# A change to a kernel

A Trainium2 kernel in Tile for eight cores. Each change is traced through the code before it is run; then its result is given, and at the end why.

## The reference

~~~python
import numpy as np
import jax
import jax.numpy as jnp
def _softmax(x, axis=-1):
    return jax.nn.softmax(x, axis=axis)
def _gelu(x):
    return jax.nn.gelu(x, approximate=True)
def _silu(x):
    return jax.nn.silu(x)
def _sigmoid(x):
    return jax.nn.sigmoid(x)
def _layernorm(x, axis=-1, eps=1e-05):
    m = jnp.mean(x, axis=axis, keepdims=True)
    v = jnp.var(x, axis=axis, keepdims=True)
    return (x - m) / jnp.sqrt(v + eps)
def _scatter_add(tgt, idx, src, axis=0):
    return tgt.at[idx].add(src)
def _segment_sum(src, seg, n):
    return jax.ops.segment_sum(src, seg, n)
kernel_name = 'mk_macaron_d1_jaxref_r4_767e16'
def setup_float32(seed: int=0):
    np.random.seed(seed)
    _w = jnp.asarray
    def _L0_attn_setup():
        import jax, jax.numpy as jnp
        import numpy as np
        EMBED = 256
        HEADS = 16
        key = jax.random.key(0)
        ks = jax.random.split(key, 6)
        N, S = (1, 1024)
        half = EMBED // 2
        x = jax.random.normal(ks[0], (N, S, EMBED), dtype=jnp.float32)
        Wq = jax.random.normal(ks[1], (half, half), dtype=jnp.float32) * 0.02
        Wk = jax.random.normal(ks[2], (half, half), dtype=jnp.float32) * 0.02
        Wv = jax.random.normal(ks[3], (half, half), dtype=jnp.float32) * 0.02
        Wo = jax.random.normal(ks[4], (EMBED, half), dtype=jnp.float32) * 0.02
        bo = jnp.zeros((EMBED,), dtype=jnp.float32)
        return {'x': x, 'Wq': Wq, 'Wk': Wk, 'Wv': Wv, 'Wo': Wo, 'bo': bo}
    _L0_attn_in = _L0_attn_setup()
    def _L0_ffn_setup():
        import jax, jax.numpy as jnp
        import numpy as np
        B, N, D = (4, 512, 256)
        SPARSITY = 0.01
        key = jax.random.key(0)
        k1, k2, k3 = jax.random.split(key, 3)
        x = jax.random.normal(k1, (B, N, D), dtype=jnp.float32)
        spatial = jax.random.normal(k2, (D, D), dtype=jnp.float32) * 0.02
        freq = jnp.fft.fft(spatial, axis=-1)
        k = int(D * SPARSITY)
        mag = jnp.abs(freq)
        kth = jax.lax.top_k(mag, k)[0][:, -1:]
        w_sparse = jnp.where(mag >= kth, freq, 0.0 + 0j)
        bias = jax.random.normal(k3, (D,), dtype=jnp.float32) * 0.01
        return {'x': x, 'w_freq_real': jnp.real(w_sparse).astype(jnp.float32), 'w_freq_imag': jnp.imag(w_sparse).astype(jnp.float32), 'bias': bias}
    _L0_ffn_in = _L0_ffn_setup()
    _d = {'L0_attn_x': _L0_attn_in['x'], 'L0_attn_Wq': _L0_attn_in['Wq'], 'L0_attn_Wk': _L0_attn_in['Wk'], 'L0_attn_Wv': _L0_attn_in['Wv'], 'L0_attn_Wo': _L0_attn_in['Wo'], 'L0_attn_bo': _L0_attn_in['bo'], 'L0_ffn_w_freq_real': _L0_ffn_in['w_freq_real'], 'L0_ffn_w_freq_imag': _L0_ffn_in['w_freq_imag'], 'L0_ffn_bias': _L0_ffn_in['bias']}
    _x0 = _d['L0_attn_x']
    _d['L0_attn_x'] = jax.random.normal(jax.random.fold_in(jax.random.key(0), 1), (8, 512, 256), dtype=_x0.dtype)
    del _x0
    return _d
def reference_float32(L0_attn_x, L0_attn_Wq, L0_attn_Wk, L0_attn_Wv, L0_attn_Wo, L0_attn_bo, L0_ffn_w_freq_real, L0_ffn_w_freq_imag, L0_ffn_bias):
    def _L0_attn_ref(x, Wq, Wk, Wv, Wo, bo):
        import jax, jax.numpy as jnp
        import numpy as np
        EMBED = 256
        HEADS = 16
        N, S, E = x.shape
        H = HEADS
        Dh = E // 2 // H
        scale = float(E // H) ** 0.5
        left = x[..., :E // 2]
        q = (left @ Wq.T).reshape(N, S, H, Dh)
        k = (left @ Wk.T).reshape(N, S, H, Dh)
        v = (left @ Wv.T).reshape(N, S, H, Dh)
        energy = jnp.einsum('nqhd,nkhd->nqkh', q, k)
        att = jax.nn.softmax(energy / scale, axis=2)
        out = jnp.einsum('nqkh,nkhd->nqhd', att, v)
        out = out.reshape(N, S, E // 2)
        return out @ Wo.T + bo
    def _L0_ffn_ref(x, w_freq_real, w_freq_imag, bias):
        import jax, jax.numpy as jnp
        import numpy as np
        B, N, D = (4, 512, 256)
        SPARSITY = 0.01
        w = jax.lax.complex(w_freq_real, w_freq_imag)
        x_freq = jnp.fft.fft(x, axis=-1)
        y_freq = jnp.einsum('bnd,do->bno', x_freq, w)
        y = jnp.real(jnp.fft.ifft(y_freq, axis=-1))
        return y + bias
    x = L0_attn_x
    x = x + 0.5 * _L0_ffn_ref(_layernorm(x, axis=-1), L0_ffn_w_freq_real, L0_ffn_w_freq_imag, L0_ffn_bias)
    x = x + _L0_attn_ref(_layernorm(x, axis=-1), L0_attn_Wq, L0_attn_Wk, L0_attn_Wv, L0_attn_Wo, L0_attn_bo)
    x = x + 0.5 * _L0_ffn_ref(_layernorm(x, axis=-1), L0_ffn_w_freq_real, L0_ffn_w_freq_imag, L0_ffn_bias)
    return x
_drawn_inputs = setup_float32
def setup_float32(seed=0):
    import zlib
    import numpy as np
    out = dict(_drawn_inputs(seed))
    spreads = {'L0_attn_bo': (0.0, 0.1)}
    factors = {'L0_attn_Wq': 8.0,
     'L0_attn_Wk': 8.0,
     'L0_attn_Wv': 8.0,
     'L0_attn_Wo': 8.0,
     'L0_ffn_bias': 6.884}
    for name, (base, spread) in spreads.items():
        noise = np.random.default_rng([zlib.crc32(name.encode()), seed]).standard_normal(out[name].shape)
        drawn = base * np.exp(spread * noise) if base else spread * noise
        out[name] = jnp.asarray(drawn.astype(out[name].dtype))
    for name, factor in factors.items():
        out[name] = (out[name] * factor).astype(out[name].dtype)
    return out
def setup_inputs():
    return {k: jnp.asarray(v).astype(jnp.bfloat16) for k, v in setup_float32(0).items()}
def reference(**inputs):
    out = reference_float32(**{k: v.astype(jnp.float32) for k, v in inputs.items()})
    return jax.tree.map(lambda v: v.astype(jnp.bfloat16), out)
~~~

## The kernel

This version passes the check below.

~~~python
import numpy as np
import ml_dtypes
import concourse.bass as bass
import concourse.tile as tile
from concourse import mybir
BF = mybir.dt.bfloat16
F32 = mybir.dt.float32
ALU = mybir.AluOpType
ACTF = mybir.ActivationFunctionType
PSUM = bass.MemoryType.PSUM
S, D, HD = 512, 256, 128
EPS = 1e-5
BANK = 2048
SAFE_LO, SAFE_HI = 2.0**-90, 2.0**90
def input_shard_spec():
    return {"L0_attn_x": (("core_a", "core_b", "hbm"), None, None)}
def _dft_table():
    n = np.arange(256)
    th = 2.0 * np.pi * ((n[:128, None] * n[None, :]) % 256) / 256.0
    c, s = np.cos(th), np.sin(th)
    cz = c.copy()
    cz[0] = 0.0
    (ce, co), (se, so), (ze, zo) = ((m[:, 0::2], m[:, 1::2]) for m in (c, s, cz))
    return np.concatenate([ce, se, -ce, co, so, -co, -so, ze, zo], axis=1).astype(ml_dtypes.bfloat16)
def _small_table():
    p = np.arange(128)
    diags = [np.diag(((p % 32) // 8 == j).astype(np.float64)) for j in range(4)]
    rows = np.zeros((128, 256))
    rows[0, :] = 0.5
    rows[1, 128:] = 1.0
    first = np.zeros((128, 256))
    first[0, :] = 1.0
    return np.concatenate([np.eye(128), rows, first] + diags, axis=1).astype(ml_dtypes.bfloat16)
def kernel(tc, ins, outs):
    nc = tc.nc
    x_in, out = ins["L0_attn_x"], outs[0]
    dft = nc.inline_tensor(_dft_table(), "dft_table")
    small = nc.inline_tensor(_small_table(), "small_table")
    head_rows = nc.inline_tensor(np.repeat(np.eye(16), 8, axis=0).astype(np.float32), "head_rows")
    groups = [list(range(8))]
    ET = mybir.EngineType
    with (
        tc.sbuf_pool(name="const", bufs=1) as cp,
        tc.sbuf_pool(name="work", bufs=1) as wp,
        tc.sbuf_pool(name="ptiles", bufs=12) as pp,
        tc.sbuf_pool(name="tail", bufs=2) as tp,
        tc.sbuf_pool(name="exact", bufs=1) as xp,
        tc.tile_pool(name="psum", bufs=1, space=PSUM) as ps,
        tc.manual_schedule(engines={ET.PE, ET.Activation, ET.DVE, ET.Pool}),
    ):
        def bank(name, b, shape, dtype=F32):
            return ps.tile(shape, dtype, name=name, offset=b * BANK)
        nc.scalar.preload_act_table_set("natural_log_exp_and_others")
        cs = cp.tile([128, 9, 128], BF, name="cs")
        w = [cp.tile([128, 2, D], BF, name=f"w{i}") for i in range(2)]
        xs = [cp.tile([128, 2, D], BF, name=f"xs{h}") for h in range(2)]
        sm = cp.tile([128, 1152], BF, name="sm")
        rows = cp.tile([128, D], BF, name="rows")
        warm = cp.tile([128, 512], BF, name="warm")
        nc.vector.memset(warm[:], 0.0)
        nc.vector.memset(rows[:], 0.0)
        xv = x_in[0].rearrange("(t p) d -> p t d", p=128)
        dfv = dft.rearrange("p (b c) -> p b c", c=128)
        nc.sync.dma_start(out=w[0][:], in_=ins["L0_ffn_w_freq_real"].rearrange("(t p) o -> p t o", p=128))
        nc.scalar.dma_start(out=w[1][:], in_=ins["L0_ffn_w_freq_imag"].rearrange("(t p) o -> p t o", p=128))
        nc.sync.dma_start(out=cs[:, 0:3, :], in_=dfv[:, 0:3, :])
        nc.scalar.dma_start(out=cs[:, 3:6, :], in_=dfv[:, 3:6, :])
        nc.scalar.dma_start(out=xs[0][:], in_=xv[:, 0:2, :])
        nc.sync.dma_start(out=sm[:, 0:640], in_=small[:, 0:640])
        nc.scalar.dma_start(out=xs[1][:], in_=xv[:, 2:4, :])
        nc.sync.dma_start(out=cs[:, 6:9, :], in_=dfv[:, 6:9, :])
        nc.gpsimd.dma_start(out=rows[0:1, :], in_=ins["L0_ffn_bias"][None, :])
        nc.gpsimd.dma_start(out=rows[1:2, :], in_=ins["L0_attn_bo"][None, :])
        wqkv = cp.tile([128, 3, HD], BF, name="wqkv")
        for i, n in enumerate(["L0_attn_Wq", "L0_attn_Wk", "L0_attn_Wv"]):
            nc.gpsimd.dma_start(out=wqkv[:, i, :], in_=ins[n][:, :])
        bo_c = cp.tile([128, 2], BF, name="bo_c")
        nc.gpsimd.dma_start(out=bo_c[:], in_=ins["L0_attn_bo"].rearrange("(t p) -> p t", p=128))
        nc.sync.dma_start(out=sm[:, 640:1152], in_=small[:, 640:1152])
        wo = cp.tile([128, 2, HD], BF, name="wo")
        nc.sync.dma_start(out=wo[:], in_=ins["L0_attn_Wo"].rearrange("(t p) h -> p t h", p=128))
        bias_b = cp.tile([128, D], BF, name="bias_b")
        nc.sync.dma_start(out=bias_b[:], in_=ins["L0_ffn_bias"][None, :].to_broadcast((128, D)))
        ident = sm[:, 0:128]
        selectors = (sm[:, 128:256], sm[:, 256:384])
        first_row = sm[:, 384:640]
        diags = sm[:, 640:1152]
        eps_t = cp.tile([128, 1], F32, name="eps_t")
        nc.vector.memset(eps_t[:], EPS)
        nhalf = cp.tile([128, 2], F32, name="nhalf")
        nc.vector.memset(nhalf[:], -0.5)
        off = cp.tile([128, 128], BF, name="off")
        off_last = cp.tile([128, 64], BF, name="off_last")
        ones = cp.tile([128, 64], BF, name="ones")
        nc.vector.memset(ones[:], 1.0)
        mean = cp.tile([128, 128], BF, name="mean")
        nc.vector.memset(mean[:], 1.0 / 256)
        rowc = cp.tile([128, D], BF, name="rowc")
        nc.vector.memset(rowc[:], 0.0)
        vm = [cp.tile([128, 4, 2, HD], BF, name=f"vm{i}") for i in range(2)]
        om = cp.tile([128, 4, HD], BF, name="om")
        for i in range(2):
            nc.gpsimd.memset(vm[i][:], 0.0)
        nc.gpsimd.memset(om[:], 0.0)
        for j in range(4):
            nc.gpsimd.memset(om[:, j, :].rearrange("p (c e) -> p c e", e=32)[:, :, 8 * j : 8 * j + 8], 1.0)
        hb = cp.tile([128, D], F32, name="hb")
        z1 = [wp.tile([128, D], BF, name=f"z1_{t}") for t in range(4)]
        z1t = [wp.tile([128, 2, 256], BF, name=f"z1t{h}") for h in range(2)]
        mm_w = [wp.tile([128, D], BF, name=f"mm_w{i}") for i in range(2)]
        womat = wp.tile([128, 2 * D], BF, name="womat")
        wqm = wp.tile([128, 512], BF, name="wqm")
        wkvt = wp.tile([128, 2, HD], BF, name="wkvt")
        mmc = [wp.tile([128, D], BF, name=f"mmc{i}") for i in range(2)]
        fold = [[wp.tile([128, D], BF, name=f"fold{i}{e}") for e in range(2)] for i in range(2)]
        xc = [wp.tile([128, D], BF, name=f"xc{t}") for t in range(4)]
        sq = [wp.tile([128, 2, 128], BF, name=f"sq{t}") for t in range(2)] + [wp.tile([128, 2, 256], BF, name="sq2")]
        rsb = [wp.tile([128, n], F32, name=f"rsb{i}") for i, n in enumerate((128, 128, 256))]
        bo_f = cp.tile([128, 2], F32, name="bo_f")
        nm1 = [wp.tile([128, 2], F32, name=f"nm1_{h}") for h in range(2)]
        xtb = [wp.tile([128, 2, 256], BF, name=f"xtb{h}") for h in range(2)]
        ones_f = cp.tile([128, 128], F32, name="ones_f")
        nc.gpsimd.memset(ones_f[:], 1.0)
        ve2 = wp.tile([128, 2], F32, name="ve2")
        rs2 = wp.tile([128, 2], F32, name="rs2")
        diag2 = [wp.tile([128, 128], F32, name=f"diag2{n}") for n in range(2)]
        negm = wp.tile([1, 1], F32, name="negm")
        junk0 = wp.tile([1, D], BF, name="junk0")
        at = [wp.tile([128, 512], BF, name=f"at{i}") for i in range(2)]
        x1ct = wp.tile([128, 2, S], BF, name="x1ct")
        z2t = [wp.tile([128, n], BF, name=f"z2t_{i}") for i, n in enumerate((128, 128, 256))]
        kt_s = [wp.tile([128, n], BF, name=f"kt_{i}") for i, n in enumerate((128, 128, 256))]
        qm = [wp.tile([128, 4, 128], BF, name=f"qm{b}") for b in range(4)]
        mv1 = [wp.tile([128, 2, 2], F32, name=f"mv1_{h}") for h in range(2)]
        rs1 = [wp.tile([128, 2], F32, name=f"rs1_{h}") for h in range(2)]
        def z2t_of(t):
            return z2t[t][:] if t < 2 else z2t[2][:, (t - 2) * 128 : (t - 1) * 128]
        def k_of(t):
            return kt_s[t][:] if t < 2 else kt_s[2][:, (t - 2) * 128 : (t - 1) * 128]
        def rstd(dst, var, on_act=True):
            if on_act:
                nc.scalar.activation(dst, var, ACTF.Ln, bias=eps_t[0 : dst.shape[0], :])
                nc.scalar.activation(dst, dst, ACTF.Exp, scale=-0.5)
            else:
                nc.gpsimd.tensor_scalar(out=dst, in0=var, scalar1=EPS, scalar2=1.0, op0=ALU.add, op1=ALU.mult)
                nc.gpsimd.tensor_tensor(out=dst, in0=dst, in1=nhalf[0 : dst.shape[0], 0 : dst.shape[1]], op=ALU.pow)
        def stats(dst, src, name):
            st = wp.tile([128, 6], F32, name=name)
            nc.vector.bn_stats(out=st[:], in_=src)
            return lambda: nc.vector.bn_aggr(out=dst, in_=st[:])
        def xhat(t):
            h, n = divmod(t, 2)
            nc.vector.tensor_scalar(
                out=z1[t][:], in0=xs[h][:, n, :], scalar1=mv1[h][:, n, 0:1], scalar2=rs1[h][:, n : n + 1],
                op0=ALU.subtract, op1=ALU.mult,
            )
        def mm(out_, lhsT, rhs, start, stop, **kw):
            nc.tensor.matmul(out_, lhsT=lhsT, rhs=rhs, start=start, stop=stop, skip_group_check=True, **kw)
        wps = bank("wps", 7, [128, 512])
        for _ in range(6):
            mm(wps[:], warm[:, 0:128], warm[:], True, True)
        for i in range(2):
            nc.vector.memset(w[i][0:1, 0, :], 0.0)
            for e, op in enumerate((ALU.add, ALU.subtract)):
                nc.vector.tensor_tensor(out=fold[i][e][:], in0=w[i][:, 0, :], in1=w[i][:, 1, :], op=op)
        nc.scalar.activation(junk0[:], rows[0:1, :], ACTF.Copy, scale=-1.0 / 256, accum_out=negm[:])
        nc.scalar.activation(rowc[0:1, :], rows[0:1, :], ACTF.Identity, bias=negm[:])
        pa = [bank(f"pa{i}", i, [128, 2, 256]) for i in range(2)]
        for e in range(2):
            for ot in range(2):
                mm(pa[ot][:, e, :], fold[0][e][:, ot * 128 : ot * 128 + 128], cs[:, 3 * e : 3 * e + 2, :], e == 0, False)
        for ot in range(2):
            for e in range(2):
                mm(
                    pa[ot][:, e, :], fold[1][e][:, ot * 128 : ot * 128 + 128], cs[:, 3 * e + 1 : 3 * e + 3, :],
                    False, True,
                )
        def heat(n, b, name):
            ph = bank(name, b, [128, 512])
            for _ in range(n):
                mm(ph[:], warm[:, 0:128], warm[:], True, True)
        heat(2, 2, "ph0")
        def ln1_stats(h):
            return [stats(mv1[h][:, n, :], xs[h][:, n, :], f"st1_{2 * h + n}") for n in range(2)]
        def ln1_aggr(h, ag):
            ag[0]()
            ag[1]()
            nc.vector.tensor_scalar(out=nm1[h][:], in0=mv1[h][:, :, 0], scalar1=-1.0, scalar2=None, op0=ALU.mult)
        def xcentred(t):
            h, n = divmod(t, 2)
            nc.gpsimd.tensor_scalar(
                out=xc[t][:], in0=xs[h][:, n, :], scalar1=nm1[h][:, n : n + 1], scalar2=1.0, op0=ALU.add, op1=ALU.mult
            )
        ln1_aggr(0, ln1_stats(0))
        xcentred(0)
        xcentred(1)
        nc.gpsimd.tensor_copy(out=bo_f[:], in_=bo_c[:])
        natural = [
            (at[ot][:].rearrange("p (c m t) -> p t c m", c=2, t=2), pa[ot][:].rearrange("p t (c m) -> p t c m", c=2))
            for ot in range(2)
        ]
        nc.scalar.copy(out=natural[0][0], in_=natural[0][1])
        rstd(rs1[0][:], mv1[0][:, :, 1])
        nc.vector.tensor_copy(out=natural[1][0], in_=natural[1][1])
        xhat(0)
        xhat(1)
        ag = ln1_stats(1)
        def x1_pre(t, dst, with_bo, start, q0=0, qn=128):
            h, n = divmod(t, 2)
            mm(dst, ident[:, q0 : q0 + qn], xs[h][:, n, :], start, False)
            mm(dst, selectors[with_bo][:, 0:qn], rows[:], False, False)
        def x1_main(t, dst, stop, q0=0, qn=128):
            h, n = divmod(t, 2)
            for dt in range(2):
                mm(dst, z1t[h][:, dt, n * 128 + q0 : n * 128 + q0 + qn], mm_w[dt][:], False, stop and dt == 1)
        def z1_transpose(h):
            pt = bank(f"pt{h}", 3, [128, 4, 128], BF)
            for n in range(2):
                for dt in range(2):
                    nc.tensor.transpose(pt[:, 2 * dt + n, :], z1[2 * h + n][:, dt * 128 : dt * 128 + 128], ident)
            return [
                (z1t[h][:, :, n * 128 : n * 128 + 128], pt[:].rearrange("p (d n) f -> p n d f", d=2)[:, n])
                for n in range(2)
            ]
        pm = [bank(f"pm{i}", 4 + i, [128, D]) for i in range(2)]
        rhs2 = {(0, 0): cs[:, 7:9, :], (0, 1): cs[:, 1:5:3, :], (1, 0): cs[:, 0:6:5, :], (1, 1): cs[:, 1:7:5, :]}
        for n, (ot, ri) in enumerate([(0, 1), (0, 0), (1, 0), (1, 1)]):
            for jt in range(2):
                lo = ri * 256 + jt * 128
                mm(pm[jt][:], at[ot][:, lo : lo + 128], rhs2[ot, ri], n == 0, n == 3)
        z1c = z1_transpose(0)
        def m_evac(dst, jt, on_act):
            o_ = dst[jt][:].rearrange("p (m t) -> p t m", t=2)
            i_ = pm[jt][:].rearrange("p (t m) -> p t m", t=2)
            if on_act:
                nc.scalar.mul(out=o_, in_=i_, mul=0.5 / 256)
            else:
                nc.vector.tensor_scalar(out=o_, in0=i_, scalar1=0.5 / 256, scalar2=None, op0=ALU.mult)
        m_evac(mmc, 0, True)
        m_evac(mmc, 1, False)
        nc.scalar.copy(out=z1c[0][0], in_=z1c[0][1])
        nc.vector.tensor_copy(out=z1c[1][0], in_=z1c[1][1])
        pwq = bank("pwq", 2, [128, 512])
        mm(pwq[:], wqkv[:, 0, :], diags, True, True)
        pw = bank("pw", 7, [128, 256], BF)
        for i in range(2):
            nc.tensor.transpose(pw[:, i * 128 : i * 128 + 128], wqkv[:, 1 + i, :], ident)
        ln1_aggr(1, ag)
        rstd(rs1[1][:], mv1[1][:, :, 1], False)
        xcentred(2)
        xcentred(3)
        nc.vector.tensor_copy(out=wqm[:], in_=pwq[:])
        nc.vector.tensor_copy(out=wkvt[:], in_=pw[:].rearrange("p (a b) -> p a b", a=2))
        xt = {}
        def xt_part(i, b, pre=True, main=True):
            tiles = [(0,), (1,), (2, 3)][i]
            h, cn = tiles[0] // 2, 128 * len(tiles)
            c0 = tiles[0] % 2 * 128
            if pre:
                xt[i] = bank(f"xt{i}", b, [128, 2, cn])
            for dt in range(2 if pre else 0):
                mm(xt[i][:, dt, :], rowc[:, dt * 128 : dt * 128 + 128], sm[:, 128 : 128 + cn], dt == 0, False)
                for m, t in enumerate(tiles):
                    mm(xt[i][:, dt, m * 128 : m * 128 + 128], xc[t][:, dt * 128 : dt * 128 + 128], ident, False, False)
            for dt in range(2 if main else 0):
                for kt in range(2):
                    mm(
                        xt[i][:, dt, :], mmc[kt][:, dt * 128 : dt * 128 + 128], z1t[h][:, kt, c0 : c0 + cn],
                        False, kt == 1,
                    )
        def square(i):
            nc.scalar.activation(sq[i][:], xt[i][:], ACTF.Square)
        def variance(i, b):
            pv = bank(f"pvar{i}", b, [128, rsb[i].shape[1]])
            for dt in range(2):
                mm(pv[:], mean[:], sq[i][:, dt, :], dt == 0, dt == 1)
            rstd(rsb[i][:], pv[:])
        def z2_of(i):
            nc.vector.tensor_tensor(out=z2t[i][:], in0=xt[i][:, 0, :], in1=rsb[i][:], op=ALU.mult)
        def keep(i):
            h, cn = i // 2, xt[i].shape[2]
            c0 = 128 if i == 1 else 0
            nc.vector.tensor_copy(out=xtb[h][:, :, c0 : c0 + cn], in_=xt[i][:])
        xt_part(0, 6)
        square(0)
        for jt in range(2):
            mm(pm[jt][:], at[0][:, jt * 128 : jt * 128 + 128], first_row, False, True)
        m_evac(mm_w, 0, True)
        variance(0, 0)
        xhat(2)
        xhat(3)
        z2_of(0)
        keep(0)
        m_evac(mm_w, 1, True)
        xt_part(1, 7)
        square(1)
        z1c = z1_transpose(1)
        pq = [bank(f"pq0_{i}", 1 + i, [128, 2, 128]) for i in range(2)]
        pk = bank("pk0", 0, [128, 128])
        for i in range(2):
            for j in range(2):
                jj = 2 * i + j
                mm(pq[i][:, j, :], wqm[:, jj * 128 : jj * 128 + 128], z2t[0][:], j == 0, True)
            if i == 0:
                mm(pk[:], wkvt[:, 0, :], z2t[0][:], True, True)
        nc.vector.tensor_copy(out=qm[0][:, 0:2, :], in_=pq[0][:])
        nc.scalar.copy(out=qm[0][:, 2:4, :], in_=pq[1][:])
        nc.vector.tensor_copy(out=kt_s[0][:], in_=pk[:])
        for o_, i_ in z1c:
            nc.vector.tensor_copy(out=o_, in_=i_)
        variance(1, 5)
        xt_part(2, 4, main=False)
        z2_of(1)
        keep(1)
        blocks = [(0, 128), (128, 128), (256, 128), (448, 64), (384, 64)]
        units = []
        for b, tiles in [(0, (0, 1)), (1, (0, 1)), (0, (2, 3)), (1, (2, 3)), (2, (0, 1, 2, 3)), (3, (0, 1))]:
            units += [(b, [k], ip, b * 128, 128) for k in tiles for ip in range(2)]
        units += [(b, [2, 3], ip, *blocks[b]) for b in (3, 4) for ip in range(2)]
        slots = [0, 1, 0, 1] + [(2, 0, 1)[i % 3] for i in range(len(units))]
        pts = {}
        def emit_e(u):
            if u >= len(units):
                return
            b, kts, ip, q0, qn = units[u]
            e = bank(f"e{u}", 2 * slots[u], [128, 2, 512])
            for n, kt in enumerate(kts):
                for a in range(2):
                    rsl = slice(32 * (2 * ip + a), 32 * (2 * ip + a) + 32)
                    mm(
                        e[:, a, n * 4 * qn : (n + 1) * 4 * qn].rearrange("p (j q) -> p j q", j=4), k_of(kt)[rsl, :],
                        qm[q0 // 128][rsl, :, q0 % 128 : q0 % 128 + qn], n == 0, True,
                    )
            p = pp.tile([128, 2, 512], BF, name="p", tag="p")
            pieces = len(kts) if u == len(units) - 1 else 1
            for c in range(pieces):
                csl = slice(c * 512 // pieces, (c + 1) * 512 // pieces)
                nc.scalar.activation(p[:, :, csl], e[:, :, csl], ACTF.Exp, scale=0.25)
            pts[u] = p
        def emit_av(us, od, pieces=(0, 1)):
            b, kts, _, q0, qn = units[us[0]]
            c0 = q0 % 128
            for n, kt in enumerate(kts):
                if n not in pieces:
                    continue
                for j in range(4):
                    for kind in range(2):
                        for u in us:
                            ip = units[u][2]
                            for a in range(2):
                                csl = slice(32 * (2 * ip + a), 32 * (2 * ip + a) + 32)
                                lhsT = vm[kt // 2][:, j, kt % 2, csl] if kind == 0 else om[:, j, csl]
                                lo = (n * 4 + j) * qn
                                mm(
                                    od[csl, kind, c0 : c0 + qn], lhsT, pts[u][:, a, lo : lo + qn],
                                    b > 1 and kt == 0 and j == 0 and kind == 0, True, tile_position=(0, csl.start),
                                )
        def busy(od, n, start=False):
            for _ in range(n):
                mm(od, warm[:, 0:128], warm[:, 0:256], start, True)
        emit_e(0)
        emit_e(1)
        pk = bank("pk1", 7, [128, 128])
        mm(pk[:], wkvt[:, 0, :], z2t[1][:], True, True)
        nc.vector.tensor_copy(out=kt_s[1][:], in_=pk[:])
        xt_part(2, 4, pre=False)
        keep(2)
        nc.vector.tensor_tensor(out=sq[2][:], in0=xtb[1][:], in1=xtb[1][:], op=ALU.mult)
        def values(i, b):
            pv = bank(f"pv{i}", b, [128, 2, HD])
            for t in range(2):
                mm(pv[:, t, :], z2t_of(2 * i + t), wkvt[:, 1, :], t == 0, True)
            for j in range(4):
                nc.vector.tensor_copy(
                    out=vm[i][:, j, :, :].rearrange("p t (c e) -> p (t c) e", e=32)[:, :, 8 * j : 8 * j + 8],
                    in_=pv[:].rearrange("p t (c e) -> p (t c) e", e=32)[:, :, 8 * j : 8 * j + 8],
                )
        def with_bo(h):
            for dt in range(2):
                nc.gpsimd.tensor_scalar(
                    out=x1ct[:, dt, h * 256 : h * 256 + 256], in0=xtb[h][:, dt, :], scalar1=bo_f[:, dt : dt + 1],
                    scalar2=1.0, op0=ALU.add, op1=ALU.mult,
                )
        def queries(b, bk):
            pq_ = bank(f"pq{b}", bk, [128, 4, 128])
            for j in range(4):
                mm(pq_[:, j, :], wqm[:, j * 128 : j * 128 + 128], z2t_of(b), j == 0, True)
            nc.vector.tensor_copy(out=qm[b][:], in_=pq_[:])
        emit_e(2)
        queries(1, 6)
        heat(1, 7, "ph2")
        emit_e(3)
        def second_half_3():
            pv = bank("pvar2", 7, [128, 2])
            for n in range(2):
                for dt in range(2):
                    mm(
                        pv[:, n : n + 1], sq[2][:, dt, n * 128 : n * 128 + 128], mean[:, 0:1],
                        n == 0 and dt == 0, dt == 1,
                    )
            nc.vector.tensor_scalar(out=ve2[:], in0=pv[:], scalar1=EPS, scalar2=None, op0=ALU.add)
            nc.gpsimd.tensor_tensor(out=rs2[:], in0=ve2[:], in1=nhalf[:], op=ALU.pow)
        def diagonals():
            for n in range(2):
                nc.vector.tensor_scalar(
                    out=diag2[n][:], in0=ident, scalar1=rs2[:, n : n + 1], scalar2=None, op0=ALU.mult
                )
        def second_half_4():
            prs = bank("prs", 7, [128, 256])
            for n in range(2):
                mm(prs[:, n * 128 : n * 128 + 128], ones_f[:], diag2[n][:], n == 0, True)
            nc.vector.tensor_tensor(out=z2t[2][:], in0=xtb[1][:, 0, :], in1=prs[:], op=ALU.mult)
        def second_half_5():
            pk = bank("pk23", 7, [128, 256])
            mm(pk[:], wkvt[:, 0, :], z2t[2][:], True, True)
            nc.vector.tensor_copy(out=kt_s[2][:], in_=pk[:])
        def wo_m():
            pwm = bank("pwm", 7, [128, 2 * D])
            for et in range(2):
                mm(pwm[:, et * 128 : et * 128 + 128], wo[:, et, :], ident, et == 0, True)
            for et in range(2):
                mm(pwm[:, D:], wo[:, et, :], mm_w[et][:], False, et == 1)
            nc.vector.tensor_copy(out=womat[:], in_=pwm[:])
        last = len(blocks) - 1
        def norm(b, od):
            qn = blocks[b][1]
            c0 = blocks[b][0] % 128
            src_d, src_o = od[:, 1, c0 : c0 + qn], od[:, 0, c0 : c0 + qn]
            if b < last - 1:
                ods = tp.tile([128, 2, qn], F32, name="ods", tag=f"ods{qn}")
                nc.vector.tensor_copy(out=ods[:], in_=od[:, :, 0:qn])
                src_d, src_o = ods[:, 1, :], ods[:, 0, :]
            rd = tp.tile([128, qn], F32, name="rd", tag=f"rd{qn}")
            nc.vector.reciprocal(out=rd[:], in_=src_d)
            att = tp.tile([128, qn], BF, name="att", tag=f"att{qn}")
            nc.vector.tensor_mul(out=att[:], in0=src_o, in1=rd[:])
            clamped = tp.tile([128, qn], F32, name="clamped", tag=f"clamped{qn}")
            nc.gpsimd.tensor_scalar(
                out=clamped[:], in0=rd[:], scalar1=SAFE_LO, scalar2=SAFE_HI, op0=ALU.max, op1=ALU.min
            )
            to = off_last[:] if b == last else off[:, 0:qn] if b == 0 else clamped[:]
            nc.gpsimd.tensor_tensor(out=to, in0=rd[:], in1=clamped[:], op=ALU.subtract)
            if 0 < b < last:
                nc.gpsimd.tensor_tensor(out=off[:, 0:qn], in0=off[:, 0:qn], in1=clamped[:], op=ALU.add)
            return b, att
        pxs = {}
        def x1_rows(t, dst):
            x1_pre(t, dst, True, True)
            x1_main(t, dst, False)
        def x1_ffn(t, dst, start):
            for dt in range(2):
                mm(dst, x1ct[:, dt, t * 128 : t * 128 + 128], mm_w[dt][:], start and dt == 0, False)
        def finish_pre(b, bk):
            both = bank(f"px{b}", bk, [128, 2, D])
            pxs[b] = [both[:, i, :] for i in range(2)]
            x1_rows(b, pxs[b][0])
            x1_ffn(b, pxs[b][1], False)
        def rows_of(b):
            return slice(64, 128) if b == 3 else slice(0, blocks[b][1])
        def finish_a(b, att):
            r = rows_of(b)
            px = pxs[min(b, 3)]
            for i in range(2):
                kw = {"tile_position": (0, r.start)} if b > 2 else {}
                mm(px[i][r], att[:], womat[:, i * D : (i + 1) * D], False, True, **kw)
            st3 = tp.tile([128, 6], F32, name="st3", tag="st3")
            mv3 = tp.tile([128, 2], F32, name="mv3", tag="mv3")
            rs3 = tp.tile([128, 1], F32, name="rs3", tag="rs3")
            x2h = tp.tile([128, D], F32, name="x2h", tag="x2h")
            nc.vector.bn_stats(out=st3[r, :], in_=px[0][r])
            nc.vector.bn_aggr(out=mv3[r, :], in_=st3[r, :])
            rstd(rs3[r, :], mv3[r, 1:2], b > 2)
            if b == 3:
                return b, rs3, x2h
            nc.vector.tensor_add(out=x2h[r, :], in0=px[0][r], in1=hb[r, :])
            return b, rs3, x2h
        def exchange(src, dst, repeat="R p f -> S p R f"):
            with tc.collective(replica_groups=groups, shared_outs=[dst[:]], sems=1) as cc:
                (recv,) = cc.sems
                inc = cc.remote_dma_broadcast_einops(dst[:], src[:], remote_sem=recv, repeat=repeat)
                cc.wait_inc(recv, inc, acquire=[dst[:]])
        evs = [wp.tile([rows_of(b).stop, 8, D + 2 * (b == last)], BF, name=f"ev{b}") for b in range(len(blocks))]
        def finish_b(b, rs3, x2h):
            q0, qn = blocks[b]
            r = rows_of(b)
            px = pxs[min(b, 3)]
            w = D + 2 * (b == last)
            ob = wp.tile([r.stop, w], BF, name=f"ob{b}")
            if b == last:
                pf = bank("pf", 2, [128, 192])
                junk = wp.tile([qn, 192], BF, name="junk")
                mm(pf[0:qn, 0:128], ones[:, 0:qn], off[:], True, True)
                mm(pf[0:qn, 128:192], ones[:, 0:qn], off_last[:], False, True)
                nc.scalar.activation(
                    junk[:], pf[0:qn, :], ACTF.Identity, accum_out=ob[:, D:w].bitcast(F32)
                )
            if b == 3:
                nc.vector.tensor_add(out=ob[r, :], in0=px[0][r], in1=x2h[r, :])
            else:
                nc.vector.scalar_tensor_tensor(
                    out=ob[r, 0:D], in0=px[1][r], scalar=rs3[r, :], in1=x2h[r, :], op0=ALU.mult, op1=ALU.add
                )
            ev = evs[b]
            inc = cc.remote_dma_broadcast_einops(ev[r], ob[r], remote_sem=cc.sems[b], repeat="R p f -> S p R f")
            cc.wait_inc(cc.sems[b], inc, acquire=[ev[r]])
            nc.sync.dma_start(out=out[:, q0 : q0 + qn, :].rearrange("r p d -> p r d"), in_=ev[r, :, 0:D])
        def exact():
            hm = xp.tile([128, 16], F32, name="hm")
            xob = xp.tile([128, 4, D], BF, name="xob")
            xev = xp.tile([128, 8, 4, D], BF, name="xev")
            nc.sync.dma_start(out=hm[:], in_=head_rows[:, :])
            qa = xp.tile([128, 4, 128], BF, name="qa")
            ka = xp.tile([128, S], BF, name="ka")
            vx = xp.tile([128, 4, HD], BF, name="vx")
            acc = xp.tile([128, 4, 128], F32, name="acc")
            qh = xp.tile([128, 4, 128], BF, name="qh")
            for i, (k0, kn) in enumerate(((0, 128), (128, 128), (256, 256))):
                nc.scalar.copy(out=ka[:, k0 : k0 + kn], in_=kt_s[i][:])
            nc.gpsimd.memset(acc[:], 0.0)
            for i in range(2):
                vi = vx[:, 2 * i : 2 * i + 2, :]
                nc.gpsimd.tensor_tensor(out=vi, in0=vm[i][:, 0, :, :], in1=vm[i][:, 1, :, :], op=ALU.add)
                for j in (2, 3):
                    nc.gpsimd.tensor_tensor(out=vi, in0=vi, in1=vm[i][:, j, :, :], op=ALU.add)
            for b in range(4):
                nc.gpsimd.tensor_tensor(out=qa[:, b, :], in0=qm[b][:, 0, :], in1=qm[b][:, 1, :], op=ALU.add)
                for j in (2, 3):
                    nc.gpsimd.tensor_tensor(out=qa[:, b, :], in0=qa[:, b, :], in1=qm[b][:, j, :], op=ALU.add)
            with tc.For_i(0, 16) as h:
                rows_h = hm[:, bass.ds(h, 1)]
                nc.vector.tensor_scalar(out=qh[:], in0=qa[:], scalar1=rows_h, scalar2=None, op0=ALU.mult)
                for b in range(4):
                    e = bank(f"xe{b}", b % 2, [128, S])
                    mm(e[:], qh[:, b, :], ka[:], True, True)
                    top = xp.tile([128, 1], F32, name=f"top{b}")
                    den = xp.tile([128, 1], F32, name=f"den{b}")
                    pe = xp.tile([128, S], F32, name=f"pe{b}")
                    pn = xp.tile([128, S], BF, name=f"pn{b}")
                    pnt = xp.tile([128, 4, 128], BF, name=f"pnt{b}")
                    nc.vector.tensor_reduce(out=top[:], in_=e[:], op=ALU.max, axis=mybir.AxisListType.X)
                    nc.vector.tensor_scalar(out=top[:], in0=top[:], scalar1=-0.25, scalar2=None, op0=ALU.mult)
                    nc.scalar.activation(pe[:], e[:], ACTF.Exp, bias=top[:], scale=0.25, accum_out=den[:])
                    nc.vector.reciprocal(out=den[:], in_=den[:])
                    nc.vector.tensor_scalar(out=pn[:], in0=pe[:], scalar1=den[:], scalar2=None, op0=ALU.mult)
                    pt_ = bank(f"xt{b}", 2 + b % 2, [128, 4, 128], BF)
                    for kt in range(4):
                        nc.tensor.transpose(pt_[:, kt, :], pn[:, kt * 128 : kt * 128 + 128], ident)
                    nc.vector.tensor_copy(out=pnt[:], in_=pt_[:])
                    po = bank(f"xo{b}", 4 + b % 2, [128, 128])
                    for kt in range(4):
                        mm(po[:], vx[:, kt, :], pnt[:, kt, :], kt == 0, kt == 3)
                    nc.vector.scalar_tensor_tensor(
                        out=acc[:, b, :], in0=po[:], scalar=rows_h, in1=acc[:, b, :], op0=ALU.mult, op1=ALU.add
                    )
            for b in range(4):
                att = xp.tile([128, 128], BF, name=f"xatt{b}")
                nc.vector.tensor_copy(out=att[:], in_=acc[:, b, :])
                px = bank(f"xpx{b}", 7, [128, 2, D])
                x1_pre(b, px[:, 0, :], True, True)
                x1_main(b, px[:, 0, :], False)
                for dt in range(2):
                    mm(px[:, 1, :], x1ct[:, dt, b * 128 : b * 128 + 128], mm_w[dt][:], False, False)
                for i in range(2):
                    mm(px[:, i, :], att[:], womat[:, i * D : (i + 1) * D], False, True)
                st = xp.tile([128, 6], F32, name=f"xst{b}")
                mv = xp.tile([128, 2], F32, name=f"xmv{b}")
                rs = xp.tile([128, 1], F32, name=f"xrs{b}")
                x2h = xp.tile([128, D], F32, name=f"xx2h{b}")
                nc.vector.bn_stats(out=st[:], in_=px[:, 0, :])
                nc.vector.bn_aggr(out=mv[:], in_=st[:])
                rstd(rs[:], mv[:, 1:2])
                nc.vector.tensor_add(out=x2h[:], in0=px[:, 0, :], in1=hb[:])
                nc.vector.scalar_tensor_tensor(
                    out=xob[:, b, :], in0=px[:, 1, :], scalar=rs[:], in1=x2h[:], op0=ALU.mult, op1=ALU.add
                )
            exchange(xob, xev, "R p b f -> S p R b f")
            for b in range(4):
                nc.sync.dma_start(
                    out=out[:, b * 128 : b * 128 + 128, :].rearrange("r p d -> p r d"), in_=xev[:, :, b, :]
                )
        def half_of_bias():
            nc.gpsimd.tensor_scalar(out=hb[:], in0=bias_b[:], scalar1=0.5, scalar2=0.0, op0=ALU.mult, op1=ALU.add)
        second_half_3()
        od01 = bank("od01", 6, [128, 2, 2, 128])
        half = pend = None
        before = {0: [], 1: [], 2: [], 3: [lambda: emit_e(10)]}
        after = {
            0: [second_half_4, lambda: emit_e(7), half_of_bias],
            1: [second_half_5, lambda: busy(od, 2), lambda: emit_e(8)],
            2: [lambda: emit_e(9), lambda: values(1, 7), lambda: with_bo(0), lambda: with_bo(1)],
            3: [lambda: queries(2, 7)], 4: [wo_m], 5: [lambda: queries(3, 7)],
        }
        heat(2, 5, "ph3")
        emit_e(4)
        values(0, 7)
        diagonals()
        emit_e(5)
        busy(od01[:, 0], 1, True)
        emit_e(6)
        with tc.collective(replica_groups=groups, shared_outs=[ev[:] for ev in evs], sems=len(evs)) as cc:
            for n in range(16):
                us = (2 * n, 2 * n + 1)
                b = units[2 * n][0]
                if n < 8:
                    od = od01[:, b]
                elif n in (8, 12):
                    od = bank(f"od{b}", 6, [128, 2, 128])
                for step in before.get(n, [lambda u=u: emit_e(u) for u in (2 * n + 3, 2 * n + 4) if u < 31]):
                    step()
                if n < 15:
                    emit_av(us, od)
                for step in after.get(n, ()):
                    step()
                if n in (8, 10):
                    finish_b(*half)
                if n in (5, 7, 11):
                    pend = norm(b, od)
                if n in (6, 9, 11):
                    finish_pre((6, 9, 11).index(n), 7)
                if n in (6, 9, 12):
                    half = finish_a(*pend)
                if n == 13:
                    emit_e(31)
                    finish_b(*half)
                if n == 14:
                    pend = norm(b, od)
                    pxs[3] = [bank(f"px3_{i}", i, [128, D])[:] for i in range(2)]
                    x1_rows(3, pxs[3][0])
                    x1_ffn(3, pxs[3][1], True)
                if n == 15:
                    emit_av(us[0:1], od)
                    half = finish_a(*pend)
                    emit_av(us[1:2], od, [0])
                    emit_av(us[1:2], od, [1])
                    _, rs3, x2h = half
                    mm(pxs[3][0][64:], selectors[0][:, 64:], rows[:], False, True, tile_position=(0, 64))
                    nc.scalar.mul(out=x2h[64:, :], in_=pxs[3][1][64:], mul=rs3[64:, :])
                    pend = norm(b, od)
            last_half = finish_a(*pend)
            finish_b(*half)
            finish_b(*last_half)
        flag = wp.tile([1, 1], F32, name="flag")
        nc.vector.tensor_reduce(
            out=flag[:], in_=evs[last][0:1, :, D : D + 2].bitcast(F32), op=ALU.add, axis=mybir.AxisListType.XY
        )
        unsafe = nc.values_load(
            flag[:].bitcast(mybir.dt.int32), skip_runtime_bounds_check_because="only compared with zero"
        )
        with tc.If(unsafe != 0, preferred_fallthrough_block=False):
            exact()
~~~

## The check

Each version is built for the chip and then run in the instruction-level simulator with its race detector on. The run must end, and the outputs must be finite and agree with the reference within bounds. A version can fail by a data race, a semaphore race, a deadlock, NaN or inf, wrong values, a read of memory that it has not written, or a refusal by the build. The simulator fills memory that was never written with NaN and refuses most reads of bytes that still belong to an earlier tile. Tile gives a tile its slot at its first write; tiles of one tag take their slots in the order in which the code first writes them, while other ready work may be reordered; a deadlock over slots is found when the kernel is built.

## Change 1, to the kernel above

~~~diff
--- before.py
+++ after.py
@@ -360,7 +360,7 @@
                 mm(od, warm[:, 0:128], warm[:, 0:256], start, True)
         emit_e(0)
         emit_e(1)
-        pk = bank("pk1", 7, [128, 128])
+        pk = bank("pk1", 6, [128, 128])
         mm(pk[:], wkvt[:, 0, :], z2t[1][:], True, True)
         nc.vector.tensor_copy(out=kt_s[1][:], in_=pk[:])
         xt_part(2, 4, pre=False)
@@ -387,11 +387,11 @@
                 mm(pq_[:, j, :], wqm[:, j * 128 : j * 128 + 128], z2t_of(b), j == 0, True)
             nc.vector.tensor_copy(out=qm[b][:], in_=pq_[:])
         emit_e(2)
-        queries(1, 6)
-        heat(1, 7, "ph2")
+        queries(1, 7)
+        heat(1, 6, "ph2")
         emit_e(3)
         def second_half_3():
-            pv = bank("pvar2", 7, [128, 2])
+            pv = bank("pvar2", 6, [128, 2])
             for n in range(2):
                 for dt in range(2):
                     mm(
@@ -426,7 +426,7 @@
             qn = blocks[b][1]
             c0 = blocks[b][0] % 128
             src_d, src_o = od[:, 1, c0 : c0 + qn], od[:, 0, c0 : c0 + qn]
-            if b < last - 1:
+            if b < last:
                 ods = tp.tile([128, 2, qn], F32, name="ods", tag=f"ods{qn}")
                 nc.vector.tensor_copy(out=ods[:], in_=od[:, :, 0:qn])
                 src_d, src_o = ods[:, 1, :], ods[:, 0, :]
@@ -626,17 +626,17 @@
                     pend = norm(b, od)
                     pxs[3] = [bank(f"px3_{i}", i, [128, D])[:] for i in range(2)]
                     x1_rows(3, pxs[3][0])
-                    x1_ffn(3, pxs[3][1], True)
                 if n == 15:
                     emit_av(us[0:1], od)
+                    emit_av(us[1:2], od, [0])
+                    x1_ffn(3, pxs[3][1], True)
+                    emit_av(us[1:2], od, [1])
+                    last_pend = norm(b, od)
                     half = finish_a(*pend)
-                    emit_av(us[1:2], od, [0])
-                    emit_av(us[1:2], od, [1])
                     _, rs3, x2h = half
                     mm(pxs[3][0][64:], selectors[0][:, 64:], rows[:], False, True, tile_position=(0, 64))
                     nc.scalar.mul(out=x2h[64:, :], in_=pxs[3][1][64:], mul=rs3[64:, :])
-                    pend = norm(b, od)
-            last_half = finish_a(*pend)
+            last_half = finish_a(*last_pend)
             finish_b(*half)
             finish_b(*last_half)
         flag = wp.tile([1, 1], F32, name="flag")
~~~

### Trace

1. The hunks in order.
- Hunk 1: tile `pk1` goes from PSUM bank 7 to bank 6.
- Hunk 2: `queries(1, ...)` (tile `pq1`) goes from bank 6 to 7. `ph2` goes from 7 to 6, and `pvar2` from 7 to 6.
- Hunk 3: in `norm`, the guard `b < last - 1` becomes `b < last`. With five blocks `last` is 4, so block 3 now takes the `ods` copy, under a new tag `ods64` of shape [128, 2, 64] F32.
- Hunk 4: `x1_ffn(3, ...)` moves from n == 14 into n == 15, between two `emit_av` calls. The last `norm` moves ahead of `finish_a(*pend)` under the name `last_pend`, and the final `finish_a` takes `last_pend`.

2. Hunk 1, bank 6. Who held it before `pk1`? `xt_part(0, 6)` filled `xt0`. Its readers are `square(0)`, `z2_of(0)` and `keep(0)`, all issued before `emit_e(0)`. `emit_e(0)` and `emit_e(1)` use slots 0 and 1, which are banks 0 to 3. `pk1` is written by one matmul with start True and read by `nc.vector.tensor_copy(out=kt_s[1][:], in_=pk[:])`. All accesses are Tile accesses, so the handover waits are generated. Nothing else lives in bank 6 here.

3. Hunk 2, bank 7. `xt_part(1, 7)` filled `xt1`, whose readers `square(1)`, `z2_of(1)` and `keep(1)` precede `queries(1, 7)`. `pq1` is [128, 4, 128] F32, 2048 bytes, exactly one bank. Its first matmul carries start (`j == 0`). The other three write disjoint columns whose bits that start cleared, so they overwrite. The next user of bank 7 is `values(0, 7)`, after the copy into `qm[1]`.

4. Hunk 2, bank 6 again. The order is `pk1`, then `ph2` (one matmul, never read), then `pvar2`, then `od01`. `pvar2` starts at n == 0, dt == 0. Column 1 finds its bits clear, overwrites, then adds. It is read into `ve2` before `busy(od01[:, 0], 1, True)` makes the first write of `od01`. That start clears the whole bank, as the Trainium skill's PSUM page states for the zero region, so `od01[:, 1]` overwrites at its first matmul. The swap of banks holds.

5. Hunk 3, by numbers. First the units: the six pairs in the first loop give 4 + 4 + 4 + 4 + 8 + 4 = 28. Units 24 to 27 are b = 3, key tiles 0 and 1, q0 = 3 * 128 = 384, qn = 128. Then `units += [(b, [2, 3], ip, *blocks[b]) for b in (3, 4) for ip in range(2)]` gives 28 and 29 as (3, [2, 3], ip, 448, 64) and 30 and 31 as (4, [2, 3], ip, 384, 64).

6. Where do they land in `od`? In `emit_av`, `c0 = q0 % 128`.
- n = 12 and 13: units 24 to 27, c0 = 0, columns 0:128, keys 0 to 255 for queries 384 to 511.
- n = 14: units 28 and 29, c0 = 448 % 128 = 64, columns 64:128, keys 256 to 511.
- n = 15: units 30 and 31, c0 = 0, columns 0:64, keys 256 to 511.

So at the end of n = 14 columns 64:128 are complete and columns 0:64 hold half the keys of queries 384 to 447.

7. What does `norm(3, od)` at n = 14 read? `qn` is 64 and `c0` is 64, and `src_d, src_o = od[:, 1, c0 : c0 + qn], od[:, 0, c0 : c0 + qn]` selects 64:128. The new guard, 3 < 4, then runs `nc.vector.tensor_copy(out=ods[:], in_=od[:, :, 0:qn])`, which copies columns 0:64, and both sources are rebound to `ods`. The copy has no `c0`. For blocks 0, 1 and 2 `c0` is 0 and `od[:, :, 0:qn]` was the right range; block 3 is the only one now taking the copy whose `c0` is not 0.

8. Consequence. `att` of block 3 becomes the numerator over the denominator of queries 384 to 447, over keys 0 to 255 only. `finish_a` multiplies it by `womat` into `px[i][64:128]`, the rows of queries 448 to 511, whose residual comes from `x1_rows(3, ...)`. So 64 of each core's 512 rows get the attention of other queries. Are the bytes written? Yes, by units 24 to 27, so there is no NaN and no refused read. The values are finite.

9. How large? Wq, Wk, Wv and Wo are drawn at 0.16, so q, k and v have elements near 0.16 * sqrt(128) = 1.8. The logits over 4 spread by about 2, so the softmax is peaked and differs from query to query. The output projection scales by about 1.8 again. The error is a sizeable fraction of the attention term, next to an x of order 1, on one eighth of the rows.

10. Could the fallback `exact()` repair it? `off` collects `rd - clamped`. The half-sum denominators are positive and ordinary, far inside 2^-90 to 2^90, so the differences are 0 and `unsafe` is 0. The true denominators of block 3 are no longer examined. The fallback does not run.

11. Does anything race around this copy? It reads PSUM bank 6 on VectorE, and at n = 15 `emit_av(us[0:1], od)` writes columns 0:64 of the same tile on TensorE. Tile serializes two engines on the same bank within a tensor, so the matmuls follow the copy. The new operand is a PSUM read with an F32 SBUF write, legal for VectorE. `ods64` adds two slots of 512 bytes, a small growth.

12. Hunk 4, PSUM. `pxs[3]` holds banks 0 and 1. Their last earlier user is unit 29: `slots[29]` is entry 25 of the repeated triple, 25 % 3 = 1, slot 0. Units 30 and 31 take slots 1 and 2, banks 2 to 5. `x1_ffn(3, pxs[3][1], True)` still starts bank 1 before `finish_a(*pend)` adds to it, so accumulation is right.

13. Hunk 4, slots and order. `att64` now has block 3's and block 4's tiles live together, and `att64`, `rd64` and `clamped64` get two tiles each against `bufs=2`. No third is asked for, so no cycle over slots arises. `norm(4)` reads columns 0:64 with c0 = 0 after both pieces of unit 31, and GpSimd's `off` sum for block 3 precedes it. `last_pend` is set at n = 15 and used after the loop. No deadlock closes here.

14. Weighing. The bank swaps, the moved matmuls and the renamed result all trace clean. The certain fault on every schedule is the copy of columns 0:64 for block 3 in place of 64:128: finite, written, ordered data from the wrong queries with half the keys. The forecast is a run that ends and disagrees with the reference on the rows 448 to 511 of each core's sequence.

Verdict before the run: it gives wrong values (chance of passing: 3 in 100).

### Result

The version gave wrong values.

~~~text
AssertionError: relative error 3.569556e-01 > 2e-2
assert 0.356955632389651 < 0.02
~~~

## Trying a fix

Steps 7 and 8 found the fault: the copy into `ods` takes columns 0:64 for block 3, whose `c0` is 64. The relative error 0.357 against 2e-2 fits the wrong attention on 64 of each core's 512 rows. The copy needs `c0`; the wider guard can stay.

~~~diff
--- before.py
+++ after.py
@@ -429,5 +429,5 @@
             if b < last:
                 ods = tp.tile([128, 2, qn], F32, name="ods", tag=f"ods{qn}")
-                nc.vector.tensor_copy(out=ods[:], in_=od[:, :, 0:qn])
+                nc.vector.tensor_copy(out=ods[:], in_=od[:, :, c0 : c0 + qn])
                 src_d, src_o = ods[:, 1, :], ods[:, 0, :]
             rd = tp.tile([128, qn], F32, name="rd", tag=f"rd{qn}")
~~~

The copy now takes columns 64:128 for block 3, complete after units 28 and 29; blocks 0 to 2 keep `c0` 0. Block 4 bypasses the copy. No tile, slot or byte is added, and the copy stays ordered against the matmuls of n == 15 on the same bank. A second fault hidden behind the wrong values is the remaining risk, and the bank swaps and moved calls show none. Chance of passing: 93 in 100.

The patched version passed the check.

The pass confirms that the slice was what failed, and that the moved calls and bank swaps raise nothing the check sees alongside it; no run tested those hunks alone, and the patched version was not run on a chip. The patch cures the fault: block 3's `ods` now holds its own columns 64:128. It gives up no part of the change and adds no wait. No other printed copy drops `c0`.

## Why change 1 failed

The rule comes from the code: a copy that replaces a slice must take the columns that the slice selected, since both sources are then rebound to it. Before the change, the guard `b < last - 1` let only blocks 0, 1 and 2 reach the copy, each with `c0` = 0, and block 3 read `od` directly through its own `c0`. A chip would compute the same wrong rows, since the addresses themselves are wrong; that is not run.

The trace in hindsight. The forecast was right, by the real cause. Step 7 decided it, by setting `c0` = 64 against the copy's `0:qn`; step 6 supplied which queries sat in columns 0:64. Both hold. Step 9's size of the error was an estimate; the result settles only that it exceeds the bound. The trace named no second fault, and the patched version, with the bank swaps and the moved calls kept, showed none.

To carry over. When a guard is widened so that a new block takes a copy path, recompute the copy's slice for that block's offset; here `0:qn` was right only while `c0` was 0.
